# A change to a kernel

A Trainium2 kernel in raw Bass. Each change is traced through the code before it is run; then its result is given, and at the end why.

## The inputs

From the reference program:

~~~python
kernel_name = 'mk_gnn_preln_d1_gnn_r32_4bff94'
_drawn_inputs = setup_inputs
def setup_inputs(seed: int=0):
    np.random.seed(seed)
    _w = jnp.asarray
    def _rec_inputs():
        import jax
        import jax.numpy as jnp
        _gk = jax.random.key(seed)
        x = -1.686e-05 + 1 * jax.random.normal(jax.random.fold_in(_gk, 1), (3125, 160), jnp.float32)
        _s = jax.random.randint(jax.random.fold_in(_gk, 2), (25000,), 0, 3125, jnp.int32)
        _d = jax.random.randint(jax.random.fold_in(_gk, 3), (25000,), 0, 3125, jnp.int32)
        _loop = jnp.arange(3125, dtype=jnp.int32)
        src = jnp.concatenate([_s, _d, _loop])
        dst = jnp.concatenate([_d, _s, _loop])
        _o = jnp.argsort(dst, stable=True)
        src = src[_o]
        dst = dst[_o]
        edge_attr_4 = -0.000107899 + 1.00008 * jax.random.normal(jax.random.fold_in(_gk, 11), (53125, 4), jnp.float32)
        edge_attr_8 = jax.random.uniform(jax.random.fold_in(_gk, 12), (53125, 8), jnp.float32, 0.0, 1)
        return (x, src, dst, edge_attr_4, edge_attr_8)
    x, src, dst, edge_attr_4, edge_attr_8 = _rec_inputs()
    def _L0_gnn_setup():
        import jax, jax.numpy as jnp
        import numpy as np
        N = 50000
        E = 25000
        MUL0 = 64
        MUL1 = 32
        NB = 8
        HID = 64
        WNUM = MUL0 + MUL0 + MUL1 + MUL1
        D_IN = MUL0 + 3 * MUL1
        AVG_DEG = E / N
        key = jax.random.key(seed)
        ks = jax.random.split(key, 16)
        p = lambda i, s: jax.random.normal(ks[i], s, jnp.float32)
        return {'node_features': p(0, (N, D_IN)), 'edge_sh': p(1, (E, 4)), 'edge_embed': jax.random.uniform(ks[2], (E, NB), jnp.float32), 'W1_s': p(3, (MUL0, MUL0)), 'W1_v': p(4, (MUL1, MUL1)), 'fc_w1': p(5, (NB, HID)), 'fc_b1': jnp.zeros((HID,), jnp.float32), 'fc_w2': p(6, (HID, WNUM)) * 0.1, 'fc_b2': jnp.zeros((WNUM,), jnp.float32), 'W2_s': p(7, (96, 96)), 'W2_v': p(8, (96, MUL1)), 'Wsc_s': p(9, (MUL0, 96)), 'Wsc_v': p(10, (MUL1, MUL1)), 'edge_index': jax.random.randint(ks[11], (2, E), 0, N)}
    _L0_gnn_all = _L0_gnn_setup()
    _L0_gnn_in = {k: v for k, v in _L0_gnn_all.items() if k in ('W1_s', 'W1_v', 'fc_w1', 'fc_b1', 'fc_w2', 'fc_b2', 'W2_s', 'W2_v', 'Wsc_s', 'Wsc_v')}
    del _L0_gnn_all
    return {'x': x, 'src': src, 'dst': dst, 'edge_attr_4': edge_attr_4, 'edge_attr_8': edge_attr_8, 'L0_gnn_W1_s': _L0_gnn_in['W1_s'], 'L0_gnn_W1_v': _L0_gnn_in['W1_v'], 'L0_gnn_fc_w1': _L0_gnn_in['fc_w1'], 'L0_gnn_fc_b1': _L0_gnn_in['fc_b1'], 'L0_gnn_fc_w2': _L0_gnn_in['fc_w2'], 'L0_gnn_fc_b2': _L0_gnn_in['fc_b2'], 'L0_gnn_W2_s': _L0_gnn_in['W2_s'], 'L0_gnn_W2_v': _L0_gnn_in['W2_v'], 'L0_gnn_Wsc_s': _L0_gnn_in['Wsc_s'], 'L0_gnn_Wsc_v': _L0_gnn_in['Wsc_v']}
def setup_inputs(seed=0):
    import zlib
    import numpy as np
    out = dict(_drawn_inputs(seed))
    spreads = {'L0_gnn_fc_b1': (0.0, 0.1), 'L0_gnn_fc_b2': (0.0, 0.1)}
    factors = {}
    for name, (base, spread) in spreads.items():
        noise = np.random.default_rng([zlib.crc32(name.encode()), seed]).standard_normal(out[name].shape)
        drawn = base * np.exp(spread * noise) if base else spread * noise
        out[name] = jnp.asarray(drawn.astype(out[name].dtype))
    for name, factor in factors.items():
        out[name] = (out[name] * factor).astype(out[name].dtype)
    return out
~~~

## The kernel

This version passes the check below. Parts that the changes do not touch are left out, as marked.

~~~python
from contextlib import ExitStack
import concourse.bass as bass
from concourse import mybir
F32 = mybir.dt.float32
I32 = mybir.dt.int32
ALU = mybir.AluOpType
ACT = mybir.ActivationFunctionType
AX = mybir.AxisListType
N = 3125
E = 53125
D = 160
S0, V0, NC = 64, 32, 3
VD = V0 * NC
NB, HID, WN = 8, 64, 192
TE = 128
QT = 4
NQ = -(-E // (TE * QT))
NT = NQ * QT
EP = NT * TE
SLOTS = 4
NI = NQ // SLOTS
WIN = 12
AC = 4
NTN = 125
NN = N // NTN
WIDE = 112
G = 5
NG = NN // G
LEAD = 3
EPS = 1e-5
DVE_CLEAR = 8192
WARM_NODES = 17
PC = 320
RAW_FROM, RAW_TO = 1, NI - 1
NR = RAW_TO - RAW_FROM
RG = 6
HEAD_RAW = 2
assert NR % RG == 0
NS, ROWS = 6, 32
SLOW_FROM = NI - NS
NA, ACT_ROWS = 3, 18
ACT_FROM = NI - NA
LAST = E - (NT - 1) * TE
FETCHED = [((SLOW_FROM + m) * SLOTS + 1) * QT + QT - 1 for m in range(NS)] + [
# ... lines 45 to 47 left out
def build(nc, x, src_raw, src_t, src_q, dst_t, dst_q, sh_t, emb_t, w1s, w1v, fc1, fb1, fc2, fb2, w2s, w2v, wscs, wscv, out):
    ctx = ExitStack()
    with ctx:
        def sb(name, shape, dt=F32):
            return ctx.enter_context(nc.sbuf_tensor(name, shape, dt))
        def sem(name):
            return ctx.enter_context(nc.semaphore(name))
# ... lines 55 to 64 left out
        fc1_sb = sb("fc1_sb", [128, 2 * HID])
        emb = sb("emb", [128, SLOTS, 2 * TE])
# ... lines 67 to 69 left out
        hid = sb("hid", [128, 2, 2, TE])
# ... lines 71 to 75 left out
        M = sb("M", [128, QT, WIN])
        S = sb("S", [128, 2, QT, WIN, 4])
# ... lines 78 to 81 left out
        ps = ctx.enter_context(nc.psum_tensor("ps", [128, 8, 512], F32))
# ... lines 83 to 94 left out
        table = nc.dram_tensor("table", [N, D], F32, kind="Internal").ap()
# ... lines 96 to 98 left out
        def vec(ap):
            return ap.rearrange("p (m c) -> p c m", c=NC)
        tmp = ctx.enter_context(ExitStack())
        def sbt(name, shape, dt=F32):
            return tmp.enter_context(nc.sbuf_tensor(name, shape, dt))
# ... lines 104 to 146 left out
        TABLE_IN = 32 * len(stores)
        def hT_ps(t):
            return ps[0:VD, t % 4, 0:2 * NTN].rearrange("p (a n) -> p a n", a=2)
        def prod_ps(t):
            return ps[0:NTN, 4 + (t // 2) % 3, 256 * (t % 2):256 * (t % 2) + S0 + 128]
        minb_ps, most_ps = ps[:, 7, 0:NT], ps[0:1, 3, 0:NQ]
        def pair_ps(k):
            return ps[0:NTN, 4 + k % 3, :].rearrange("p (t d) -> p t d", d=256)[:, :, 0:D]
        def node_sp(sp):
            sp.dma_start(raw_i[:, :], src_raw).then_inc(s_rawi, 16)
            for g in range(NG):
                for lo, hi in ((0, WIDE), (WIDE, NTN)):
                    sp.dma_start(x_sb[lo:hi, g * G:g * G + G, :], xv[lo:hi, g * G:g * G + G, :]).then_inc(s_x[g], 16)
            sp.dma_start(src_sb[:, :], src_t).then_inc(s_src, 16)
            sp.dma_start(dq[:, :, :], dst_q).then_inc(s_dq, 16)
            sp.dma_start(dst_sb[:, :], dst_t).then_inc(s_idx, 16)
            for m, t in enumerate(FETCHED):
                sp.dma_start(slow_i[:, m * TE:m * TE + TE], src_q[t:t + 1, :]).then_inc(s_slow, 16)
            sp.dma_start(sh_sb[:, :, :], sh_t).then_inc(s_idx, 16)
            sp.wait_ge(s_oz, 1)
            for dst, w in other_loads:
                sp.dma_start(dst, w).then_inc(s_wo, 16)
            for t0, t1, pairs in stores:
                sp.wait_ge(s_sb, pairs)
                for lo, hi in ((0, WIDE), (WIDE, NTN)):
                    sp.dma_start(tablev[lo:hi, t0:t1, :], prod[lo:hi, t0:t1, :]).then_inc(s_tabw, 16)
            sp.wait_ge(s_spread, 1)
        def node_pool(pool):
            nc.gpsimd.memset(ident[:, :], 0.0).then_inc(s_ident, 1)
            pool.wait_ge(s_ident, 1)
            nc.gpsimd.affine_select(out=ident[:, :], in_=ident[:, :], compare_op=ALU.not_equal, fill=1.0, base=0,
                                    pattern=[[-1, 128]], channel_multiplier=1).then_inc(s_ident, 1)
            nc.gpsimd.iota(qrow[:, :], pattern=[[0, 1]], base=0, channel_multiplier=NTN,
                           allow_small_or_imprecise_dtypes=True).then_inc(s_iota, 1)
            nc.gpsimd.memset(fc1_sb[:, :], 0.0)
            nc.gpsimd.memset(fc2_sb[:, :, :], 0.0)
# ... lines 183 to 185 left out
            nc.gpsimd.iota(iota[:, :], pattern=[[1, WIN]], base=0, channel_multiplier=0,
                           allow_small_or_imprecise_dtypes=True).then_inc(s_iota, 1)
            pool.wait_ge(s_rawi, 16)
            for r in range(NR):
                nc.gpsimd.indirect_dma_start(
                    raw[:, r, :], None, x,
                    bass.IndirectOffsetOnAxis(ap=raw_i[:, r:r + 1], axis=0)).then_inc(s_raw[r // RG], 16)
            pool.wait_ge(s_src, 16)
            pool.wait_ge(s_spread, 1)
        def node_act(act):
            for dst, w in node_loads:
# ... lines 197 to 207 left out
            def h_columns(t):
                act.wait_ge(s_hT, t + 1)
                nc.scalar.activation(hT[:, t, :, :], hT_ps(t), ACT.Relu).then_inc(s_hTsb, 1)
            def products(k):
                t1 = min(2 * k + 2, NN)
                act.wait_ge(s_prod, t1)
                nc.scalar.copy(prod[:, 2 * k:t1, :], pair_ps(k)[:, 0:t1 - 2 * k, :]).then_inc(s_sb, 1)
            def clear(lo, hi):
                nc.scalar.copy(agg[:, lo:hi], zero[:, 0:1].broadcast_to([128, hi - lo])).then_inc(s_cact, 1)
            def std(g):
                act.wait_ge(s_stat, g + 1)
                sl = slice(g * G, g * G + G)
                nc.scalar.activation(rstd[:, sl], meanvar[:, sl, 1], ACT.Sqrt, bias=eps[0:NTN, 0:1]).then_inc(s_std, 1)
            def raw_std(g):
                act.wait_ge(s_rmv, g + 1)
                sl = slice(g * RG, g * RG + RG)
                nc.scalar.activation(raw_rstd[:, sl], raw_mv[:, sl, 1], ACT.Sqrt, bias=eps[:, 0:1]).then_inc(s_rstd2, 1)
# ... lines 225 to 238 left out
        def node_dve(dve):
            chain = [0]
            def link(ins):
                chain[0] += 1
                ins.then_inc(s_dve, 1)
                dve.wait_ge(s_dve, chain[0])
            def tile_stats(g):
                dve.wait_ge(s_x[g], 32)
                for t in range(g * G, g * G + G):
                    nc.vector.bn_stats(stats[:, t, :], x_sb[:, t, :]).then_inc(s_tstat, 1)
            def mean_and_variance(g):
                dve.wait_ge(s_tstat, g * G + G)
                for t in range(g * G, g * G + G):
                    ins = nc.vector.bn_aggr(meanvar[:, t, :], stats[:, t, :])
                ins.then_inc(s_stat, 1)
            def scale_and_bias(g):
                sl = slice(g * G, g * G + G)
                dve.wait_ge(s_std, g + 1)
                link(nc.vector.reciprocal(rstd[:, sl], rstd[:, sl]))
                nc.vector.scalar_tensor_tensor(nmr[:, sl], meanvar[:, sl, 0], -1.0, rstd[:, sl],
                                               ALU.mult, ALU.mult).then_inc(s_rstd, 1)
                dve.wait_ge(s_rstd, g + 1)
            def normalised(g):
                for t in range(g * G, g * G + G):
                    nc.vector.tensor_scalar(z_sb[:, t, :], x_sb[:, t, :], rstd[:, t:t + 1], nmr[:, t:t + 1],
                                            ALU.mult, ALU.add).then_inc(s_z, 1)
# ... lines 265 to 278 left out
            def output_weights():
                dve.wait_ge(s_wo, 16 * len(other_loads))
                dve.wait_ge(s_wn, 16 * len(node_loads))
                nc.vector.tensor_tensor(w_own[:, :, :], w_v_in[:, 1, :].unsqueeze(1).broadcast_to([VD, NC, V0]),
                                        own_c[:, :].unsqueeze(2).broadcast_to([VD, NC, V0]), ALU.mult)
                for ap, k in ((wo_v[:, :], c), (wo_s[0:96, :], c), (wo_s[96:128, :], c * 3.0 ** -0.5)):
                    nc.vector.tensor_scalar_mul(ap, ap, k)
            def raw_moments(g):
                dve.wait_ge(s_raw[g], 16 * RG)
                for r in range(g * RG, g * RG + RG):
                    nc.vector.bn_stats(raw_stats[:, r, :], raw[:, r, :]).then_inc(s_rstat, 1)
                dve.wait_ge(s_rstat, g * RG + RG)
                for r in range(g * RG, g * RG + RG):
                    ins = nc.vector.bn_aggr(raw_mv[:, r, :], raw_stats[:, r, :])
                ins.then_inc(s_rmv, 1)
            def raw_scale(g):
                sl = slice(g * RG, g * RG + RG)
                dve.wait_ge(s_rstd2, g + 1)
                nc.vector.reciprocal(raw_rstd[:, sl], raw_rstd[:, sl])
                nc.vector.tensor_copy(raw_mean[:, sl], raw_mv[:, sl, 0]).then_inc(s_rinv, 1)
            def windows():
                dve.wait_ge(s_idx, 32)
                dve.wait_ge(s_minb, 1)
                nc.vector.scalar_tensor_tensor(dstrel[:, 0:NT], dst_sb[:, :], float(WIN), minb_ps,
                                               ALU.add, ALU.subtract)
                nc.vector.tensor_scalar_add(base[:, :], minb_ps[0:1, :], -float(WIN)).then_inc(s_base, 1)
            def passes_needed():
                dve.wait_ge(s_row, 1)
                link(nc.vector.tensor_reduce(widest[:, :], most_ps, AX.X, ALU.max))
                nc.vector.tensor_scalar_add(widest_i[:, :], widest[:, :], 1.0).then_inc(s_spread, 1)
                dve.wait_ge(s_base, 1)
                dve.wait_ge(s_spread, 1)
            nc.vector.memset(zero[:, :], 0.0).then_inc(s_zero, 1)
            nc.vector.memset(eps[:, :], EPS).then_inc(s_zero, 1)
            nc.vector.memset(ps[64:96, 0:4, 0:2 * NTN], 0.0)
            nc.vector.memset(ps[64:96, 0, 2 * TE:3 * TE], 0.0).then_inc(s_pz, 1)
            nc.vector.memset(ones[:, :], 1.0).then_inc(s_ones, 1)
            nc.vector.memset(w_s[S0:VD, :], 0.0)
# ... lines 317 to 343 left out
        def node_pe(pe):
# ... lines 345 to 348 left out
            for t in range(NN + 2):
# ... lines 350 to 356 left out
                if t >= 2:
# ... lines 358 to 364 left out
                    nc.tensor.matmul(prod_ps(u)[:, S0:S0 + 128], hT[:, u, 1, :], w_tab[:, :],
                                     start=True, stop=True).then_inc(s_prod, 1)
            pe.wait_ge(s_ones, 1)
            pe.wait_ge(s_mm, 1)
            nc.tensor.matmul(minb_ps, ones[:, :], diag.rearrange("p q t -> p (q t)"),
                             start=True, stop=True).then_inc(s_minb, 1)
            nc.tensor.transpose(most_ps, most[:, :], ident[0:NQ, 0:NQ]).then_inc(s_row, 1)
            pe.wait_ge(s_hTsb, NN)
            pe.wait_ge(s_sb, (NN + 1) // 2)
# ... lines 374 to 377 left out
        P = sb("P", [128, 2, QT, PC])
        hr = sb("hr", [128, D])
        hrT = sb("hrT", [VD, 2, TE])
        aggT = sb("aggT", [128, AC, NTN])
        hTt = sb("hTt", [VD, 2, NTN])
# ... lines 383 to 388 left out
        p_slow = [sem(f"p_slow{m}") for m in range(len(FETCHED))]
        p_hidps, p_hid, p_w, p_prod, p_S, p_out, p_agg, p_win = (
            sem("p_" + n) for n in ("hidps", "hid", "w", "prod", "S", "out", "agg", "win"))
        p_rstat, p_rmv, p_rstd, p_rinv, p_rsub, p_rh = (
            sem("p_" + n) for n in ("rstat", "rmv", "rstd", "rinv", "rsub", "rh"))
        p_prime, p_seed, p_M = (sem("p_" + n) for n in ("prime", "seed", "M"))
        n_cols, n_ps, n_act, n_xh, n_xlast, n_gate, n_res, n_out = (
            sem("n_" + n) for n in ("cols", "ps", "act", "xh", "xlast", "gate", "res", "out"))
        pass_sems = p_emb + p_gath + p_last + p_slow + [p_rstat, p_rmv, p_rstd, p_rinv, p_rsub, p_rh, p_prime, p_seed, p_M, p_hidps, p_hid, p_w, p_prod, p_S, p_out, p_agg, p_win,
                                      n_cols, n_ps, n_act, n_xh, n_xlast, n_gate, n_res, n_out]
        hid_ps = ps[:, 0, 0:2 * TE]
        rawT_ps = ps[0:VD, 0, 2 * TE:4 * TE].rearrange("p (a n) -> p a n", a=2)
        raw_ps = ps[:, 0, 2 * TE:2 * TE + D]
        def landed(i, u):
            whole = (i + 1) * (16 * QT)
            if u == 1 and isinstance(i, int) and i >= SLOW_FROM:
                return whole - 16 * (i - SLOW_FROM + 1)
            if u == 2 and isinstance(i, int) and i >= ACT_FROM:
                return whole - 16 * (i - ACT_FROM + 1)
            if u < SLOTS - 1 or isinstance(i, int) and i < RAW_FROM:
                return whole
            return i * (16 * QT - 16) + 16 * (QT + RAW_FROM - 1)
        def w_ps(u):
            return ps[:, 2 + 2 * (u % 2):4 + 2 * (u % 2), :].rearrange("p b (j w) -> p (b j) w", j=2)
        def out_ps(q):
            bank = 0 if isinstance(q, int) and q == NQ - 2 else 6
            return ps[:, bank, 0:QT * WIN * AC].rearrange("p (j n c) -> p j n c", j=QT, c=AC)
        def last_ps(j):
            lo = WIN * AC * (j % 2) * (j < 2)
            return ps[:, (2, 2, 3, 6)[j], lo:lo + WIN * AC].rearrange("p (n c) -> p n c", c=AC)
        o_ps = [ps[0:NTN, 7, 0:WN], ps[0:NTN, 7, 0:WN], ps[0:NTN, 1, 0:WN]]
        def of(t):
            return 0 if not isinstance(t, int) or t < NN - 2 else t - (NN - 3)
        node_sp(nc.sync)
        node_pool(nc.gpsimd)
        node_act(nc.scalar)
        node_dve(nc.vector)
        node_pe(nc.tensor)
        end = nc.values_load(widest_i[0:1, 0:1], min_val=1, max_val=N + WIN,
                             skip_runtime_bounds_check_because="dst lies in [0, N)")
        def passes():
            with nc.Block() as block:
                @block.sync
                def _(sp):
                    def embeddings(i, u):
                        q = i * SLOTS + u
                        if i > 0:
                            sp.wait_ge(p_hidps, q - SLOTS + 2)
                        sp.dma_start(emb[0:2 * NB, u:u + 2, :], emb_t[:, q * 2 * TE:(q + 2) * 2 * TE].rearrange(
                            "p (u e) -> p u e", u=2)).then_inc(p_emb[u // 2], 16)
                    def store(t):
                        sp.wait_ge(n_res, t + 1)
                        sp.dma_start(out[bass.ds(t * NTN, NTN), :], res[of(t)][:, :]).then_inc(n_out, 16)
                    def fetch(m, p, r):
                        sp.dma_start(slow[p:p + 1, m, :], table[bass.ds(r, 1), :]).then_inc(p_slow[m], 16)
                    def indices(n0, n1):
                        return nc.values_load_multi_w_load_instructions(
                            slow_i[0:1, n0:n1], engines=[mybir.EngineType.SP], min_val=0, max_val=N - 1,
                            skip_runtime_bounds_check_because="src lies in [0, N)")[1]
                    for i in range(NI):
                        n0 = ROWS * (i - 1)
                        n1 = min(n0 + ROWS, NS * TE)
                        for u in range(SLOTS):
# ... lines 452 to 456 left out
                            if 0 <= n0 < n1:
                                if u == 0:
                                    idx = indices(n0, n1)
                                for n in range(n0 + ROWS * u // SLOTS, min(n0 + ROWS * (u + 1) // SLOTS, n1)):
                                    fetch(n // TE, n % TE, idx[n - n0])
                            if i == NI - 2 and u == 0:
                                m = NS + NA
                                for p, r in enumerate(indices(m * TE, m * TE + LAST)):
                                    fetch(m, p, r)
                            if i > LEAD and u == SLOTS - 1:
                                store(i - LEAD - 1)
                    store(NN - 3)
                    store(NN - 2)
                    sp.wait_ge(n_res, NN)
                    sp.dma_start(out[N - NTN:N - NTN + WIDE, :], res[2][0:WIDE, :]).then_inc(n_out, 16)
                    sp.wait_ge(n_out, 16 * NN + 16)
                @block.gpsimd
                def _(pool):
                    pool.wait_ge(s_tabw, TABLE_IN)
                    for q in range(NQ):
                        u = q % SLOTS
                        if q >= SLOTS:
                            pool.wait_ge(p_prod, q - SLOTS + 1)
                            pool.wait_ge(p_w, q - 1)
                        raw_tile = u == SLOTS - 1 and q // SLOTS >= RAW_FROM
                        slow_tile = u == 1 and q // SLOTS >= SLOW_FROM or u == 2 and q // SLOTS >= ACT_FROM
                        for j in range(QT - raw_tile - slow_tile):
                            t = q * QT + j
                            arrived = p_gath[u] if q < NQ - 1 else p_last[j]
                            nc.gpsimd.indirect_dma_start(
                                gath[:, u, j, :], None, table,
                                bass.IndirectOffsetOnAxis(ap=src_sb[:, t:t + 1], axis=0)).then_inc(arrived, 16)
                    for u in range(SLOTS):
                        pool.wait_ge(p_gath[u], landed(NI - 1 - u // (SLOTS - 1), u))
                    for j in range(QT - 1):
                        pool.wait_ge(p_last[j], 16)
                @block.scalar
                def _(act):
                    def node_columns(t, added):
                        act.wait_ge(p_agg, added)
                        if not (isinstance(t, int) and t == 0):
                            act.wait_ge(n_ps, t)
                        nc.scalar.copy(aggT[:, :, :], agg[:, bass.ds(t * (NTN * AC), NTN * AC)].rearrange(
                            "p (n c) -> p c n", c=AC))
                        nc.scalar.copy(hTt.rearrange("p a n -> p (a n)"),
                                       hT_flat[:, bass.ds(t * (2 * NTN), 2 * NTN)]).then_inc(n_cols, 1)
                    def node_tile(t):
                        k = of(t)
                        act.wait_ge(n_ps, t + 1)
                        if not (isinstance(t, int) and (t == 0 or k)):
                            act.wait_ge(n_out, t * 16)
                        nc.scalar.activation(gates[k][:, :], o_ps[k][:, S0:96], ACT.Silu)
                        nc.scalar.activation(res[k][:, 0:S0], o_ps[k][:, 0:S0], ACT.Silu).then_inc(n_act, 1)
                    def step(i, u, tile=None):
                        q = i * SLOTS + u
                        act.wait_ge(p_hidps, q + 1)
                        if not (isinstance(i, int) and q < 2):
                            act.wait_ge(p_w, q - 1)
                        ins = nc.scalar.activation(hid[:, u % 2, :, :].rearrange("p g e -> p (g e)"), hid_ps, ACT.Silu,
                                                   bias=fb1_sb[:, 0:1])
                        if i >= SLOW_FROM and u == 0:
                            act.wait_ge(p_slow[i - SLOW_FROM], 16 * TE)
                            act.wait_ge(p_prod, q - 2)
                            ins = nc.scalar.copy(gath[:, 1, QT - 1, :], slow[:, i - SLOW_FROM, :])
                        if i >= ACT_FROM and u == 1:
                            act.wait_ge(p_slow[NS + i - ACT_FROM], 16 * TE)
                            act.wait_ge(p_prod, q - 2)
                            ins = nc.scalar.copy(gath[:, 2, QT - 1, :], slow[:, NS + i - ACT_FROM, :])
                        if i >= RAW_TO and u == 2:
                            act.wait_ge(p_slow[NS + NA], 16 * LAST)
                            act.wait_ge(p_prod, q - 2)
                            ins = nc.scalar.copy(gath[:, SLOTS - 1, QT - 1, :], slow[:, NS + NA, :])
                        with_raw = RAW_FROM <= i < RAW_TO
                        if with_raw and u == 1:
                            ins = nc.scalar.copy(hrT[:, :, :], rawT_ps)
                        if with_raw and u == 2:
                            act.wait_ge(p_prod, q - 2)
                            ins = nc.scalar.copy(gath[:, SLOTS - 1, QT - 1, :], raw_ps)
                        ins.then_inc(p_hid, 1)
                        if isinstance(i, int) and i == 0 and u < 2:
                            act.wait_ge(p_prime, 2 * u + 2)
                        else:
                            act.wait_ge(p_prod, q - 1)
                        nc.scalar.copy(w_ps(u)[:, :, 0:WN],
                                       fb2_sb[:, :].unsqueeze(1).broadcast_to([128, QT, WN])).then_inc(p_seed, 1)
                        if tile is not None and u == 0:
                            node_columns(tile, q * QT - 2 * QT)
                        if tile is not None and u == 1:
                            node_tile(tile)
                        if 1 <= i:
                            fetch_rows(i, u)
# ... lines 548 to 563 left out
                    def raw_std(g):
                        act.wait_ge(p_rmv, g - HEAD_RAW + 1)
                        sl = slice(g * RG, g * RG + RG)
                        nc.scalar.activation(raw_rstd[:, sl], raw_mv[:, sl, 1], ACT.Sqrt,
                                             bias=eps[:, 0:1]).then_inc(p_rstd, 1)
# ... lines 569 to 583 left out
                def _(dve):
# ... lines 585 to 587 left out
                    dve.wait_ge(p_win, 1)
                    nc.vector.tensor_scalar_mul(base_i[:, :], base[:, :], float(AC)).then_inc(p_win, 1)
                    dve.wait_ge(p_win, 2)
                    def matches(q):
                        t = q * QT
                        if not (isinstance(q, int) and q == 0):
                            dve.wait_ge(p_S, q)
                        nc.vector.tensor_tensor(M[:, :, :], iota[:, :].unsqueeze(1).broadcast_to([128, QT, WIN]),
                                                dstrel[:, bass.ds(t, QT)].unsqueeze(2).broadcast_to([128, QT, WIN]),
                                                ALU.is_equal).then_inc(p_M, 1)
                    def selectors(q, u):
                        dve.wait_ge(p_M, q + 1)
                        nc.vector.tensor_tensor(
                            S[:, u % 2, :, :, :], M[:, :, :].unsqueeze(3).broadcast_to([128, QT, WIN, 4]),
                            sh_sb[:, bass.ds(q * QT, QT), :].unsqueeze(2).broadcast_to([128, QT, WIN, 4]),
                            ALU.mult).then_inc(p_S, 1)
                    def products(i, q, u):
                        dve.wait_ge(p_gath[u], landed(i, u))
                        dve.wait_ge(p_w, q + 1)
                        w, g, pu = w_ps(u), gath[:, u, :, :], P[:, u % 2, :, :]
                        nc.vector.tensor_tensor(pu[:, :, 0:128].rearrange("p j (a m) -> p j a m", a=2),
                                                w[:, :, 0:128].rearrange("p j (a m) -> p j a m", a=2),
                                                g[:, :, 0:S0].unsqueeze(2).broadcast_to([128, QT, 2, S0]), ALU.mult)
                        for a in range(2):
                            lo = 128 + V0 * a
                            ins = nc.vector.tensor_tensor(
                                pu[:, :, 128:PC].rearrange("p j (c a m) -> p j c a m", c=NC, a=2)[:, :, :, a, :],
                                w[:, :, lo:lo + V0].unsqueeze(2).broadcast_to([128, QT, NC, V0]),
                                g[:, :, S0:D].rearrange("p j (c m) -> p j c m", c=NC), ALU.mult)
                        ins.then_inc(p_prod, 1)
                    def last_products(j):
                        u = SLOTS - 1
                        if j < QT - 1:
                            dve.wait_ge(p_last[j], 16)
                        dve.wait_ge(p_w, NQ)
                        w, g, pj = w_ps(u)[:, j, :], gath[:, u, j, :], P[:, u % 2, j, :]
                        nc.vector.tensor_tensor(
# ... lines 625 to 627 left out
                        nc.vector.tensor_tensor(
                            pj[:, 128:PC].rearrange("p (c a m) -> p c a m", c=NC, a=2),
                            w[:, 128:WN].rearrange("p (a m) -> p a m", a=2).unsqueeze(1).broadcast_to([128, NC, 2, V0]),
                            g[:, S0:D].rearrange("p (c m) -> p c m", c=NC).unsqueeze(2).broadcast_to([128, NC, 2, V0]),
                            ALU.mult).then_inc(p_prod, 1)
                    def columns(q):
                        return nc.values_load_multi_w_load_instructions(
                            base_i[0:1, bass.ds(q * QT, QT)], engines=[mybir.EngineType.DVE], min_val=0,
                            max_val=(N - 1) * AC, skip_runtime_bounds_check_because="base is clamped to [0, N)")[1]
                    def add_windows(q, u, cols, more=True):
                        dve.wait_ge(p_out, q + 1)
                        for j in range(QT):
                            if more and j == 0:
                                matches(q + 2)
                            if more and j == 1:
                                selectors(q + 2, u)
                            if not (isinstance(q, int) and q == 0 and j == 0):
                                dve.wait_ge(p_agg, q * QT + j)
                            a = agg[:, bass.ds(cols[j], WIN * AC)]
                            nc.vector.tensor_tensor(a, out_ps(q)[:, j, :, :].rearrange("p n c -> p (n c)"), a,
                                                    ALU.add).then_inc(p_agg, 1)
                    def last_add(j, col):
                        dve.wait_ge(p_out, NQ + max(j, 1))
                        dve.wait_ge(p_agg, NT - QT + j)
                        a = agg[:, bass.ds(col, WIN * AC)]
                        nc.vector.tensor_tensor(a, last_ps(j).rearrange("p n c -> p (n c)"), a, ALU.add).then_inc(p_agg, 1)
                    def with_input(t):
                        if not (isinstance(t, int) and (t == 0 or of(t))):
                            dve.wait_ge(n_res, t)
                        nc.vector.scalar_tensor_tensor(xh[of(t)][:, :], z_flat[:, bass.ds(t * D, D)], 0.0,
                                                       x_flat[:, bass.ds(t * D, D)], ALU.max, ALU.add).then_inc(
                                                           n_xlast if of(t) else n_xh, 1)
                    def gated(t):
                        dve.wait_ge(n_act, t + 1)
                        g = gates[of(t)][:, :].unsqueeze(1).broadcast_to([NTN, NC, V0])
                        v = o_ps[of(t)][:, 96:192].rearrange("p (c m) -> p c m", c=NC)
                        nc.vector.tensor_tensor(vec(res[of(t)][:, S0:D]), v, g, ALU.mult).then_inc(n_gate, 1)
                    def residual(t):
                        if of(t):
                            dve.wait_ge(n_xlast, of(t))
                        else:
                            dve.wait_ge(n_xh, t + 1)
                        dve.wait_ge(n_gate, t + 1)
                        r = res[of(t)][:, :]
                        nc.vector.tensor_tensor(r, r, xh[of(t)][:, :], ALU.add).then_inc(n_res, 1)
                    def raw_moments(g):
                        dve.wait_ge(s_raw[g], 16 * RG)
                        for r in range(g * RG, g * RG + RG):
                            nc.vector.bn_stats(raw_stats[:, r, :], raw[:, r, :]).then_inc(p_rstat, 1)
                        dve.wait_ge(p_rstat, (g - HEAD_RAW + 1) * RG)
                        for r in range(g * RG, g * RG + RG):
                            ins = nc.vector.bn_aggr(raw_mv[:, r, :], raw_stats[:, r, :])
                        ins.then_inc(p_rmv, 1)
                    def raw_scale(g):
                        sl = slice(g * RG, g * RG + RG)
                        dve.wait_ge(p_rstd, g - HEAD_RAW + 1)
                        nc.vector.reciprocal(raw_rstd[:, sl], raw_rstd[:, sl])
                        nc.vector.tensor_copy(raw_mean[:, sl], raw_mv[:, sl, 0]).then_inc(p_rinv, 1)
                        dve.wait_ge(p_rinv, g - HEAD_RAW + 1)
                    def raw_rows(i):
                        r = i - RAW_FROM
                        nc.vector.tensor_tensor(hr[:, :], raw_flat[:, bass.ds(r * D, D)],
                                                raw_mean[:, bass.ds(r, 1)].broadcast_to([128, D]),
                                                ALU.subtract).then_inc(p_rsub, 1)
                        dve.wait_ge(p_rsub, r + 1)
                        nc.vector.scalar_tensor_tensor(hr[:, :], hr[:, :], 0.0,
                                                       raw_rstd[:, bass.ds(r, 1)].broadcast_to([128, D]),
                                                       ALU.max, ALU.mult).then_inc(p_rh, 1)
                    def step(i, u, tile=None):
                        q = i * SLOTS + u
                        if isinstance(i, int) and q < 2:
                            matches(q)
                            selectors(q, u)
                        else:
                            cols = columns(q - 2)
                            if tile is not None and u == 0:
                                dve.wait_ge(n_cols, tile + 1)
                            if isinstance(i, int) and q == NQ - 1:
                                return last(tile, u, cols)
                            add_windows(q - 2, u, cols)
                        products(i, q, u)
                        if tile is not None:
                            if u == 1:
                                with_input(tile)
                            if u == 2:
                                gated(tile)
                        if u == 2 and not (isinstance(i, int) and (i < RAW_FROM - 1 or i + 1 >= RAW_TO)):
                            if not (isinstance(i, int) and i < RAW_FROM):
                                dve.wait_ge(p_hidps, q)
                            raw_rows(i + 1)
                        if tile is not None:
                            if u == 3:
                                residual(tile)
                            if u == 3 and isinstance(i, int) and i == NI - 2:
                                with_input(NN - 2)
                                with_input(NN - 1)
                    def last(tile, u, third):
                        cols, rest = columns(NQ - 2), columns(NQ - 1)
                        add_windows(NQ - 3, u, third)
                        last_products(0)
                        residual(tile)
                        last_products(1)
                        dve.wait_ge(n_cols, NN - 1)
                        add_windows(NQ - 2, SLOTS - 2, cols, more=False)
                        last_products(2)
                        last_products(3)
                        for j in range(QT):
                            last_add(j, rest[j])
                        gated(NN - 2)
                        residual(NN - 2)
                        gated(NN - 1)
                        residual(NN - 1)
                    for i in range(LEAD + 1):
                        for u in range(SLOTS):
# ... lines 742 to 744 left out
                            if i == 1 and u < NR // RG - HEAD_RAW:
                                raw_scale(HEAD_RAW + u)
                    with dve.Fori(LEAD + 1, SLOW_FROM) as i:
                        for u in range(SLOTS):
                            step(i, u, i - LEAD)
                    for i in range(SLOW_FROM, NI):
                        for u in range(SLOTS):
                            step(i, u, i - LEAD)
                    dve.wait_ge(p_agg, NT)
                @block.tensor
                def _(pe):
                    def prime(bank):
                        nc.tensor.matmul(ps[:, bank, 0:256 + WN], x_flat[:, 0:128], x_flat[:, 0:256 + WN],
                                         start=True, stop=True).then_inc(p_prime, 1)
                    def hidden(i, q, u):
                        with_raw = not (isinstance(i, int) and (i < RAW_FROM or i >= RAW_TO))
                        if with_raw and u == 1:
                            pe.wait_ge(p_rh, i - RAW_FROM + 1)
                        pe.wait_ge(p_emb[u // 2], (i + 1) * 16)
                        if not (isinstance(q, int) and q < 1):
                            pe.wait_ge(p_hid, q)
                        ins = nc.tensor.matmul(hid_ps, fc1_sb[:, :], emb[:, u, :], start=True, stop=True)
                        if with_raw and u == 1:
                            nc.tensor.transpose(rawT_ps[0:S0, 0, :], hr[:, 0:S0], ident[:, :])
                            ins = nc.tensor.transpose(rawT_ps[:, 1, :], hr[:, S0:D], ident[:, :])
                        if with_raw and u == 2:
                            nc.tensor.matmul(raw_ps[:, 0:S0], hrT[0:S0, 0, :], w_s[0:S0, 0:S0], start=True, stop=True)
                            ins = nc.tensor.matmul(raw_ps[:, S0:D], hrT[:, 1, :], w_tab[:, 0:VD], start=True, stop=True)
                        ins.then_inc(p_hidps, 1)
                    def weights(q, u):
                        pe.wait_ge(p_hid, q + 1)
                        pe.wait_ge(p_seed, q + 1)
                        for g in range(2):
                            ins = nc.tensor.matmul(w_ps(u)[:, 2 * g:2 * g + 2, 0:WN], hid[:, u % 2, g, :], fc2_sb[:, :, :],
                                                   start=False, stop=True, skip_group_check=True)
                        ins.then_inc(p_w, 1)
                    def scatter_tile(pj, sj, oj):
                        nc.tensor.matmul(oj[0:64, :, 0:3], pj[:, 64:128], sj[:, :, 1:4], start=True, stop=True)
                        nc.tensor.matmul(oj[0:64, :, 3], pj[:, 0:64], sj[:, :, 0], start=True, stop=True)
                        for c in range(NC):
                            lo = 128 + 64 * c
                            ins = nc.tensor.matmul(oj[64:128, :, c:4:3 - c], pj[:, lo:lo + 64], sj[:, :, 0:2 + c:1 + c],
                                                   start=(c == 0), stop=(c == NC - 1), skip_group_check=True)
                        return ins
                    def scatter(q, u):
                        pe.wait_ge(p_prod, q + 1)
                        pe.wait_ge(p_S, q + 1)
                        if isinstance(q, int) and q == NQ - 2:
                            pe.wait_ge(p_hid, NQ)
                        elif not (isinstance(q, int) and q < 1):
                            pe.wait_ge(p_agg, q * QT)
                        for j in range(QT):
                            ins = scatter_tile(P[:, u % 2, j, :], S[:, u % 2, j, :, :], out_ps(q)[:, j, :, :])
                        ins.then_inc(p_out, 1)
                    def last_scatter(j):
                        u = SLOTS - 1
                        pe.wait_ge(p_prod, NQ + j)
                        if j == 0:
                            pe.wait_ge(p_S, NQ)
                        if j == 3:
                            pe.wait_ge(p_agg, NT - 2 * QT)
                        scatter_tile(P[:, u % 2, j, :], S[:, u % 2, j, :, :], last_ps(j)).then_inc(p_out, 1)
                    def own_part(o, h0, h1):
                        nc.tensor.matmul(o[:, 0:96], h0, w_s[:, S0:], start=True, stop=False, skip_group_check=True)
                        nc.tensor.matmul(o[:, 96:192], h1, w_own.rearrange("p c k -> p (c k)"),
                                         start=False, stop=False, skip_group_check=True)
                    def sums_part(o, sums):
                        nc.tensor.matmul(o[:, 0:96], sums[3], wo_s[:, :], start=False, stop=False, skip_group_check=True)
                        for k in range(NC):
                            ins = nc.tensor.matmul(o[:, 96 + V0 * k:96 + V0 * (k + 1)], sums[k][0:VD, :], wo_v[:, :],
                                                   start=False, stop=(k == NC - 1), skip_group_check=True)
                        ins.then_inc(n_ps, 1)
                    def node_tile(t):
                        pe.wait_ge(n_cols, t + 1)
                        if not (isinstance(t, int) and t == 0):
                            pe.wait_ge(n_gate, t)
                        own_part(o_ps[0], hTt[:, 0, :], hTt[:, 1, :])
                        sums_part(o_ps[0], [aggT[:, k, :] for k in range(AC)])
                    def step(i, u, tile=None):
                        q = i * SLOTS + u
                        first = isinstance(i, int) and i == 0
                        hidden(i, q, u)
                        if not (first and u < 1):
                            weights(q - 1, u - 1)
                        if not (first and u < 2):
                            scatter(q - 2, u)
                        if tile is not None and u == 1:
                            node_tile(tile)
                    for i in range(LEAD + 1):
                        for u in range(SLOTS):
                            if i == 0 and u < 2:
                                prime(2 + 2 * u)
                                prime(3 + 2 * u)
                            step(i, u, i - LEAD if i >= LEAD else None)
                    with pe.Fori(LEAD + 1, RAW_TO) as i:
                        for u in range(SLOTS):
                            step(i, u, i - LEAD)
                    for u in range(SLOTS):
                        step(RAW_TO, u, RAW_TO - LEAD)
                    weights(NQ - 1, SLOTS - 1)
                    scatter(NQ - 2, 0)
                    own_part(o_ps[2], hT[:, NN - 1, 0, :], hT[:, NN - 1, 1, :])
                    last_scatter(0)
                    last_scatter(1)
                    node_tile(NN - 2)
                    last_scatter(2)
                    last_scatter(3)
                    pe.wait_ge(p_agg, NT)
                    sums_part(o_ps[2], [agg_v[:, N - NTN:N, k] for k in range(AC)])
            nums = [s.num for s in pass_sems]
            assert max(nums) - min(nums) + 1 == len(nums)
# ... lines 856 to 860 left out
def kernel(**inputs):
# ... lines 862 to 869 left out
    emb = np.pad(a["edge_attr_8"], ((0, pad), (0, 0))).reshape(NQ, 2, 2, TE, NB).transpose(2, 4, 0, 1, 3)
    emb = emb.reshape(2 * NB, NQ * 2 * TE)
# ... lines 872 to 889 left out
    aps = [nc.dram_tensor(k, v.shape, mybir.dt.from_np(v.dtype), kind="ExternalInput").ap() for k, v in arrays.items()]
    o = nc.dram_tensor("out", (N, D), F32, kind="ExternalOutput").ap()
# ... lines 892 to 895 left out
~~~

## The check

Each version is built for the chip and then run in the instruction-level simulator with its race detector on. The run must end, and the outputs must be finite and agree with the reference within bounds. A version can fail by a data race, a semaphore race, a deadlock, NaN or inf, wrong values, a read of memory that it has not written, or a refusal by the build. The simulator fills memory that was never written with NaN and refuses most reads of bytes that still belong to an earlier tile.

## Change 1, to the kernel above

~~~diff
--- before.py
+++ after.py
@@ -396,7 +396,8 @@
             sem("n_" + n) for n in ("cols", "ps", "act", "xh", "xlast", "gate", "res", "out"))
         pass_sems = p_emb + p_gath + p_last + p_slow + [p_rstat, p_rmv, p_rstd, p_rinv, p_rsub, p_rh, p_prime, p_seed, p_M, p_hidps, p_hid, p_w, p_prod, p_S, p_out, p_agg, p_win,
                                       n_cols, n_ps, n_act, n_xh, n_xlast, n_gate, n_res, n_out]
-        hid_ps = ps[:, 0, 0:2 * TE]
+        def hid_ps(u):
+            return ps[:, u % 2, 0:2 * TE]
         rawT_ps = ps[0:VD, 0, 2 * TE:4 * TE].rearrange("p (a n) -> p a n", a=2)
         raw_ps = ps[:, 0, 2 * TE:2 * TE + D]
         def landed(i, u):
@@ -410,13 +411,12 @@
             return i * (16 * QT - 16) + 16 * (QT + RAW_FROM - 1)
         def w_ps(u):
             return ps[:, 2 + 2 * (u % 2):4 + 2 * (u % 2), :].rearrange("p b (j w) -> p (b j) w", j=2)
-        def out_ps(q):
-            bank = 0 if isinstance(q, int) and q == NQ - 2 else 6
-            return ps[:, bank, 0:QT * WIN * AC].rearrange("p (j n c) -> p j n c", j=QT, c=AC)
+        def out_ps(u):
+            return ps[:, 6 + u % 2, 0:QT * WIN * AC].rearrange("p (j n c) -> p j n c", j=QT, c=AC)
         def last_ps(j):
             lo = WIN * AC * (j % 2) * (j < 2)
-            return ps[:, (2, 2, 3, 6)[j], lo:lo + WIN * AC].rearrange("p (n c) -> p n c", c=AC)
-        o_ps = [ps[0:NTN, 7, 0:WN], ps[0:NTN, 7, 0:WN], ps[0:NTN, 1, 0:WN]]
+            return ps[:, (2, 2, 3, 7)[j], lo:lo + WIN * AC].rearrange("p (n c) -> p n c", c=AC)
+        o_ps = [ps[0:NTN, 7, 2 * TE:2 * TE + WN], ps[0:NTN, 1, 0:WN], ps[0:NTN, 0, 0:WN]]
         def of(t):
             return 0 if not isinstance(t, int) or t < NN - 2 else t - (NN - 3)
         node_sp(nc.sync)
@@ -475,9 +475,9 @@
                     pool.wait_ge(s_tabw, TABLE_IN)
                     for q in range(NQ):
                         u = q % SLOTS
-                        if q >= SLOTS:
-                            pool.wait_ge(p_prod, q - SLOTS + 1)
-                            pool.wait_ge(p_w, q - 1)
+                        if q >= SLOTS and q % 2 == 0:
+                            pool.wait_ge(p_prod, q - SLOTS + 2)
+                            pool.wait_ge(p_w, q)
                         raw_tile = u == SLOTS - 1 and q // SLOTS >= RAW_FROM
                         slow_tile = u == 1 and q // SLOTS >= SLOW_FROM or u == 2 and q // SLOTS >= ACT_FROM
                         for j in range(QT - raw_tile - slow_tile):
@@ -512,7 +512,7 @@
                         act.wait_ge(p_hidps, q + 1)
                         if not (isinstance(i, int) and q < 2):
                             act.wait_ge(p_w, q - 1)
-                        ins = nc.scalar.activation(hid[:, u % 2, :, :].rearrange("p g e -> p (g e)"), hid_ps, ACT.Silu,
+                        ins = nc.scalar.activation(hid[:, u % 2, :, :].rearrange("p g e -> p (g e)"), hid_ps(u), ACT.Silu,
                                                    bias=fb1_sb[:, 0:1])
                         if i >= SLOW_FROM and u == 0:
                             act.wait_ge(p_slow[i - SLOW_FROM], 16 * TE)
@@ -527,7 +527,7 @@
                             act.wait_ge(p_prod, q - 2)
                             ins = nc.scalar.copy(gath[:, SLOTS - 1, QT - 1, :], slow[:, NS + NA, :])
                         with_raw = RAW_FROM <= i < RAW_TO
-                        if with_raw and u == 1:
+                        if with_raw and u == 0:
                             ins = nc.scalar.copy(hrT[:, :, :], rawT_ps)
                         if with_raw and u == 2:
                             act.wait_ge(p_prod, q - 2)
@@ -634,17 +634,19 @@
                         return nc.values_load_multi_w_load_instructions(
                             base_i[0:1, bass.ds(q * QT, QT)], engines=[mybir.EngineType.DVE], min_val=0,
                             max_val=(N - 1) * AC, skip_runtime_bounds_check_because="base is clamped to [0, N)")[1]
-                    def add_windows(q, u, cols, more=True):
+                    def add_windows(q, u, cols, more=True, tile=None):
                         dve.wait_ge(p_out, q + 1)
                         for j in range(QT):
                             if more and j == 0:
                                 matches(q + 2)
                             if more and j == 1:
                                 selectors(q + 2, u)
+                            if tile is not None and j == 0:
+                                dve.wait_ge(n_act, tile + 1)
                             if not (isinstance(q, int) and q == 0 and j == 0):
                                 dve.wait_ge(p_agg, q * QT + j)
                             a = agg[:, bass.ds(cols[j], WIN * AC)]
-                            nc.vector.tensor_tensor(a, out_ps(q)[:, j, :, :].rearrange("p n c -> p (n c)"), a,
+                            nc.vector.tensor_tensor(a, out_ps(u)[:, j, :, :].rearrange("p n c -> p (n c)"), a,
                                                     ALU.add).then_inc(p_agg, 1)
                     def last_add(j, col):
                         dve.wait_ge(p_out, NQ + max(j, 1))
@@ -704,16 +706,15 @@
                                 dve.wait_ge(n_cols, tile + 1)
                             if isinstance(i, int) and q == NQ - 1:
                                 return last(tile, u, cols)
-                            add_windows(q - 2, u, cols)
+                            add_windows(q - 2, u, cols, tile=tile if u == 1 else None)
                         products(i, q, u)
                         if tile is not None:
                             if u == 1:
+                                gated(tile)
                                 with_input(tile)
-                            if u == 2:
-                                gated(tile)
-                        if u == 2 and not (isinstance(i, int) and (i < RAW_FROM - 1 or i + 1 >= RAW_TO)):
+                        if u == 0 and not (isinstance(i, int) and (i < RAW_FROM - 1 or i + 1 >= RAW_TO)):
                             if not (isinstance(i, int) and i < RAW_FROM):
-                                dve.wait_ge(p_hidps, q)
+                                dve.wait_ge(p_hidps, q + 1)
                             raw_rows(i + 1)
                         if tile is not None:
                             if u == 3:
@@ -758,13 +759,13 @@
                                          start=True, stop=True).then_inc(p_prime, 1)
                     def hidden(i, q, u):
                         with_raw = not (isinstance(i, int) and (i < RAW_FROM or i >= RAW_TO))
-                        if with_raw and u == 1:
+                        if with_raw and u == 0:
                             pe.wait_ge(p_rh, i - RAW_FROM + 1)
                         pe.wait_ge(p_emb[u // 2], (i + 1) * 16)
-                        if not (isinstance(q, int) and q < 1):
-                            pe.wait_ge(p_hid, q)
-                        ins = nc.tensor.matmul(hid_ps, fc1_sb[:, :], emb[:, u, :], start=True, stop=True)
-                        if with_raw and u == 1:
+                        if not (isinstance(q, int) and q < 2):
+                            pe.wait_ge(p_hid, q - 1)
+                        ins = nc.tensor.matmul(hid_ps(u), fc1_sb[:, :], emb[:, u, :], start=True, stop=True)
+                        if with_raw and u == 0:
                             nc.tensor.transpose(rawT_ps[0:S0, 0, :], hr[:, 0:S0], ident[:, :])
                             ins = nc.tensor.transpose(rawT_ps[:, 1, :], hr[:, S0:D], ident[:, :])
                         if with_raw and u == 2:
@@ -789,12 +790,10 @@
                     def scatter(q, u):
                         pe.wait_ge(p_prod, q + 1)
                         pe.wait_ge(p_S, q + 1)
-                        if isinstance(q, int) and q == NQ - 2:
-                            pe.wait_ge(p_hid, NQ)
-                        elif not (isinstance(q, int) and q < 1):
-                            pe.wait_ge(p_agg, q * QT)
+                        if not (isinstance(q, int) and q < 2):
+                            pe.wait_ge(p_agg, (q - 1) * QT)
                         for j in range(QT):
-                            ins = scatter_tile(P[:, u % 2, j, :], S[:, u % 2, j, :, :], out_ps(q)[:, j, :, :])
+                            ins = scatter_tile(P[:, u % 2, j, :], S[:, u % 2, j, :, :], out_ps(u)[:, j, :, :])
                         ins.then_inc(p_out, 1)
                     def last_scatter(j):
                         u = SLOTS - 1
@@ -818,29 +817,36 @@
                         pe.wait_ge(n_cols, t + 1)
                         if not (isinstance(t, int) and t == 0):
                             pe.wait_ge(n_gate, t)
-                        own_part(o_ps[0], hTt[:, 0, :], hTt[:, 1, :])
-                        sums_part(o_ps[0], [aggT[:, k, :] for k in range(AC)])
+                        own_part(o_ps[of(t)], hTt[:, 0, :], hTt[:, 1, :])
+                        sums_part(o_ps[of(t)], [aggT[:, k, :] for k in range(AC)])
                     def step(i, u, tile=None):
                         q = i * SLOTS + u
                         first = isinstance(i, int) and i == 0
-                        hidden(i, q, u)
+                        if u < SLOTS - 1:
+                            hidden(i, q + 1, u + 1)
+                        elif not (isinstance(i, int) and i == NI - 1):
+                            hidden(i + 1, q + 1, 0)
                         if not (first and u < 1):
                             weights(q - 1, u - 1)
                         if not (first and u < 2):
+                            if tile is not None and u == 3:
+                                pe.wait_ge(n_gate, tile + 1)
                             scatter(q - 2, u)
                         if tile is not None and u == 1:
                             node_tile(tile)
+                    hidden(0, 0, 0)
                     for i in range(LEAD + 1):
                         for u in range(SLOTS):
                             if i == 0 and u < 2:
                                 prime(2 + 2 * u)
                                 prime(3 + 2 * u)
                             step(i, u, i - LEAD if i >= LEAD else None)
-                    with pe.Fori(LEAD + 1, RAW_TO) as i:
+                    with pe.Fori(LEAD + 1, RAW_TO - 1) as i:
                         for u in range(SLOTS):
                             step(i, u, i - LEAD)
-                    for u in range(SLOTS):
-                        step(RAW_TO, u, RAW_TO - LEAD)
+                    for i in range(RAW_TO - 1, NI):
+                        for u in range(SLOTS):
+                            step(i, u, i - LEAD)
                     weights(NQ - 1, SLOTS - 1)
                     scatter(NQ - 2, 0)
                     own_part(o_ps[2], hT[:, NN - 1, 0, :], hT[:, NN - 1, 1, :])
~~~

### Trace

1. Hunks in order.
 - `hid_ps` becomes bank 0/1 by `u % 2`; rawT and raw stay in bank 0.
 - `out_ps` becomes bank 6/7. `last_ps(3)` moves to bank 7. `o_ps` becomes bank 7 columns 256:448, bank 1 and bank 0.
 - Pool waits only on even q, for `p_prod >= q-2` and `p_w >= q`.
 - ACT reads `hid_ps(u)` and copies `hrT` at u=0.
 - `add_windows` gains a `n_act` wait at u=1.
 - `gated` moves to u=1 and `raw_rows` to u=0.
 - PE runs `hidden` one step ahead with `p_hid >= q-1`. `scatter` waits for `p_agg >= (q-1)*QT`, plus `n_gate` at u=3. `node_tile` uses `o_ps[of(t)]`, and the loop split changes.

2. Constants: NQ=104, NT=416, NI=26, NN=25, RAW_TO=25, SLOW_FROM=20, ACT_FROM=23. `out_ps` takes 4*12*4=192 columns and ends before 256. `o_ps[0]` ends at 448, inside the bank.

3. PE order: `hidden(0,0,0)`, then step q does hidden(q+1), weights(q-1), scatter(q-2). Before the loop, i=0..3 ends with hidden(4,16,0). The loop runs i=4..23, and its last trip emits hidden(24,96,0), which is a raw iteration. Static i=24 ends with hidden(25,100,0), an integer not below RAW_TO, so no raw part. i=25 ends without hidden(104). Total: 104 increments of `p_hidps`, one each.

4. Can hidden(q) overwrite a bank still being read? It waits for `p_hid >= q-1`, so ACT step q-2 (same bank) is done, including its copy of rawT (u=0) or raw (u=2), since `ins.then_inc(p_hid, 1)` sits on the last instruction. ACT reading bank 0 while PE writes bank 1 is no shared bank. The raw product at u=2 reads `hrT` from ACT step u=0, which `p_hid >= q-1` covers. The next `hrT` write waits for `p_hidps >= 4i+1`, after the earlier raw product. This closes. Partitions 64:96 of rawT columns 256:384 were set to zero by the head memset, and raw products later write them too.

5. `hr`: raw_rows(i+1) at DVE (i,0) waits for `p_hidps >= 4i+1`, so the transposes of hidden(i,·,0) are done. PE waits for `p_rh >= i` before hidden(i,·,0): i=1 needs raw_rows(1) from DVE (0,0), i=24 needs raw_rows(24) from DVE (23,0). DVE (i,0) needs weights(4i) from PE step 4i+1, while PE first needs the row at step 4i+3. No cycle.
 Does the earlier `hr` write hit freed head memory still being stored? raw_rows(1) follows products(0), which waits on gathers issued after `pool.wait_ge(s_tabw, TABLE_IN)`, so the table stores had landed. The wait between the head's `raw_mean` and this read is in left-out lines and is not judged.

6. Embeddings: hidden(4i) now falls in PE step (i-1,3). The SP load for i waits for `p_hidps >= 4i-2`, hidden through 4i-3, issued before. Ahead of it on SP is store(i-5), needing residual(i-5) at DVE (i-2,3), which needs weights(4i-5) at PE step 4i-4. That is earlier than 4i-1, so there is no cycle. The exact embedding call lines are left out.

7. Scatter banks: scatter(s) waits for `p_agg >= 4(s-1)`, adds through s-2, the last add that reads that bank. `add_windows` receives the step's u, of the same parity as s. P and S: products(q) follows `p_out >= q-1` from the add, so scatter(q-2) has read its half. Bank 7 held `minb_ps`; scatter(1) needs `p_prod >= 2`, which DVE gives after its `s_base` wait, hence after its reads. The left-out head code for minima is not judged.

8. Bank 7 is shared by odd scatters and node tiles. Middle trip i=10, tile 7: PE step 41 does scatter(39), having waited for adds through 37, then `node_tile(7)` writes columns 256:448. The add of 39 at DVE (10,1) would read bank 7 at that time, but `dve.wait_ge(n_act, tile + 1)` stands before the j=0 add. ACT gives n_act after both its reads, which follow `n_ps`. So PE, ACT and DVE take the bank in turn. Next in bank 7 is scatter(41) at PE step 43: it waits for `n_gate >= 8` and `p_agg >= 160`, so gate and adds through 39 are both complete. The next add in bank 7 follows `gated` on DVE.
 Flags: the Trainium skill's PSUM page says a starting matmul clears a whole bank's bits, on the 32-partition quadrants it writes, but no data. Each scatter tile and each PE `node_tile(t)` call runs its whole group contiguously on PE, so none of these loses a partial sum.

9. Does the new chain deadlock? DVE (10,1) waits for n_act 8; ACT (10,1) needs hidden(41), products(39), `n_ps >= 8` and `n_out >= 112`. PE step 41 needs hid and seed through 40, products(39), adds through 37, and `n_cols >= 8`, whose `p_agg >= 152` was met at DVE step 39. Store(6) needs residual(6) at DVE (9,3). All precede. PE step 43's `n_gate >= 8` needs DVE products(41), hence weights(41) at PE step 42. This also closes.
 First tile: i=3, tile 0, scatter(9) at PE step 15 waits for n_gate 1 from DVE step 13, which comes before.

10. Moved `gated(t)`: it writes the upper part of `res[0]`. The earlier store is ordered because ACT waited for `n_out >= 16t` before n_act. `residual` still follows through `n_gate`, and `with_input` keeps `n_res >= t`. `gates[0]` is rewritten only after the next n_ps, itself behind n_gate.

11. Pool: even q=42 waits for `p_prod >= 40` (products 0..39) and then frees slots for 42 and 43, last used by 38 and 39. For 103, the wait at 102 gives products through 99. In general the odd q is covered with equality. The wait `p_w >= q` needs PE step q, whose earlier scatter(q-3) needs gathers already issued with q-4. The `n_gate` or `n_cols` waits in between need no later gather. Each slot's semaphore receives new increments only after its previous wait was passed.

12. Weights: seed q waits for `p_prod >= q-1`, unchanged, and banks 2-5 keep their priming at PE steps 0 and 1.

13. Tail. scatter(101,3) bank 7 is behind n_gate 23. weights(103) waits for `p_hid >= 104`, so banks 0 and 1 are free. scatter(102,0) uses bank 6; DVE reads it with `SLOTS - 2`, also bank 6. `own_part(o_ps[2])` takes bank 0, whose open group meets no other start. last_scatter(0) and (1) use bank 2, read only at `p_out >= 105`. `node_tile(23)` uses bank 1, read by DVE as `o_ps[1]`. last_scatter(3) in bank 7 waits for `p_agg >= 408`, adds through 101; tile 22 there is already gated. last_add(3) reads at `p_out >= 107`. sums_part goes to bank 0 after `p_agg >= 416`. DVE reaches add 102 after `n_cols >= 24`, whose ACT tail lines are left out; the diff does not alter them.

14. Weighing: no fault follows from the printed lines. The riskiest new access is the add from bank 7 at u=1 beside the node tile's matmuls and ACT reads. `dve.wait_ge(n_act, tile + 1)` closes it, with `pe.wait_ge(n_gate, tile + 1)` for the following scatter. Remaining doubt lies in left-out head waits for `raw_mean` and in the ACT and SP lines. The forecast is a pass.

Verdict before the run: it passes the check (chance of passing: 84 in 100).

### Result

The version passed the check. It also gave the right result on a Trainium2 chip.

## Why change 1 passed

A near version failed with a data race:

~~~text
PsumBankConflict: PSUM bank conflict (core 0): PE WRITE(ps) and the earlier Activation READ(ps) both use PSUM bank 1, partitions 0-31, and nothing orders them: the earlier instruction is Activation instruction #132 and engine PE is only synchronized with Activation instructions through #127.
Prior Instruction I-7970 : ACT Activation wait:S[p_w]>=12 out=[dt.float32@hid_set+256:[[512, 128], [1, 256]]] in=[dt.float32@ps_set+512:[[4096, 128], [1, 256]], dt.float32@fb1_sb_set:[[1, 128], [1, 1]], 1, 0] func=ActivationFunctionType.Silu  update:S[p_hid]++1
[cut]
~~~

From that version to this one (the hunks that bear on the fault; 5 others are left out):

~~~diff
--- before.py
+++ after.py
@@ -417,5 +417,5 @@
             lo = WIN * AC * (j % 2) * (j < 2)
             return ps[:, (2, 2, 3, 7)[j], lo:lo + WIN * AC].rearrange("p (n c) -> p n c", c=AC)
-        o_ps = [ps[0:NTN, 1, 2 * TE:2 * TE + WN], ps[0:NTN, 1, 2 * TE:2 * TE + WN], ps[0:NTN, 0, 0:WN]]
+        o_ps = [ps[0:NTN, 7, 2 * TE:2 * TE + WN], ps[0:NTN, 1, 0:WN], ps[0:NTN, 0, 0:WN]]
         def of(t):
             return 0 if not isinstance(t, int) or t < NN - 2 else t - (NN - 3)
~~~

The riskiest place is the PSUM bank that takes the node tiles. In the near version `o_ps[0]` was `ps[0:NTN, 1, 2 * TE:2 * TE + WN]`, in the bank of `hid_ps(1)`.

The message's ACT read, with `p_w>=12` and `hid_set+256`, is the Silu of q=13. PE step 13 waits for `p_hid >= 13` and `p_seed >= 13` in `weights(12)` and for `n_cols >= 1` in `node_tile(0)`; all three are given by ACT steps up to 12, before the Silu of q=13. The PE instruction is not named; it is likely a matmul of `node_tile(0)`. Its columns are disjoint from the Silu's, but the rule goes by bank and quadrant. That rule comes from the message and from the Trainium skill's PSUM page.

Moving `o_ps[0]` to bank 7 removes that pair. Bank 7 is then shared with odd scatters, and two new waits order it together with the `p_agg`, `p_out` and `n_ps` waits. `dve.wait_ge(n_act, tile + 1)` holds the add of scatter 4i-1 until PE has written the node tile and ACT has read it. `pe.wait_ge(n_gate, tile + 1)` holds scatter 4i+1 until DVE has gated it. What happens without these two waits was not run.

Of the node tiles only tile 23 uses bank 1, after `weights(NQ - 1, SLOTS - 1)` has waited for `p_hid >= 104`, when every hidden read is done.

The trace in hindsight. The forecast was right. Step 8 decided it, following bank 7 through PE, ACT and DVE; step 13 closed bank 1 for tile 23. Step 9 has one false item: "scatter(9) at PE step 15". PE step 15 runs `scatter(q - 2, u)`, which is scatter(13); DVE step 13, named there, is right, so the conclusion stands. The doubts on left-out lines, the head's `raw_mean` wait and minima code (steps 5 and 7), the embedding calls (step 6) and the ACT tail (step 13), are settled by the simulator's pass for this build; the chip's right result is a separate run.

To carry over. When a PSUM result moves to a bank that another stage also uses, list each engine's reads and writes of that bank around it and find the wait between every cross-engine pair, even where the columns are disjoint.
